# A change to a kernel

A Trainium2 kernel in Tile. Each change is traced through the code before it is run; then its result is given, and at the end why.

## The inputs

From the reference program:

~~~python
kernel_name = 'mk_adaln_d1_jaxref_r4_b07c2d'
_drawn_inputs = setup_inputs
def setup_inputs(seed: int=0):
    np.random.seed(seed)
    _w = jnp.asarray
    def _L0_attn_setup():
        import jax, jax.numpy as jnp
        import numpy as np
        B, P, D = (8, 256, 256)
        H, N = (16, 64)
        key = jax.random.key(seed)
        k1, k2, k3 = jax.random.split(key, 3)
        inputs = jax.random.normal(k1, (B, P, D), dtype=jnp.float32)
        w_qkv = jax.random.normal(k2, (H, 3, D, N), dtype=jnp.float32) * 0.05
        w_o = jax.random.normal(k3, (N * H, D), dtype=jnp.float32) * 0.05
        return {'inputs': inputs, 'w_qkv': w_qkv, 'w_o': w_o}
    _L0_attn_in = _L0_attn_setup()
    def _L0_ffn_setup():
        import jax, jax.numpy as jnp
        import numpy as np
        B, S, HID, DFF, E, K = (4, 512, 256, 1024, 8, 512)
        key = jax.random.key(seed)
        ks = jax.random.split(key, 4)
        sc_h = 1.0 / np.sqrt(HID)
        sc_f = 1.0 / np.sqrt(DFF)
        return {'x': jax.random.normal(ks[0], (B, S, HID), jnp.float32), 'router_w': jax.random.normal(ks[1], (HID, E), jnp.float32) * sc_h, 'router_b': jnp.zeros((E,), jnp.float32), 'w1': jax.random.normal(ks[2], (E, HID, DFF), jnp.float32) * sc_h, 'b1': jnp.zeros((E, DFF), jnp.float32), 'w2': jax.random.normal(ks[3], (E, DFF, HID), jnp.float32) * sc_f, 'b2': jnp.zeros((E, HID), jnp.float32)}
    _L0_ffn_in = _L0_ffn_setup()
    _L0_c = _w((lambda *s: np.random.randn(*s).astype(np.float32) * 0.05)(8, 256))
    _L0_wmod = _w((lambda *s: np.random.randn(*s).astype(np.float32) * 0.05)(256, 6 * 256) * 256 ** (-0.5))
    _d = {'L0_attn_inputs': _L0_attn_in['inputs'], 'L0_attn_w_qkv': _L0_attn_in['w_qkv'], 'L0_attn_w_o': _L0_attn_in['w_o'], 'L0_ffn_router_w': _L0_ffn_in['router_w'], 'L0_ffn_router_b': _L0_ffn_in['router_b'], 'L0_ffn_w1': _L0_ffn_in['w1'], 'L0_ffn_b1': _L0_ffn_in['b1'], 'L0_ffn_w2': _L0_ffn_in['w2'], 'L0_ffn_b2': _L0_ffn_in['b2'], 'L0_c': _L0_c, 'L0_wmod': _L0_wmod}
    _x0 = _d['L0_attn_inputs']
    _d['L0_attn_inputs'] = jax.random.normal(jax.random.fold_in(jax.random.key(seed), 1), (8, 1024, 256), dtype=_x0.dtype)
    del _x0
    return _d
def setup_inputs(seed=0):
    import zlib
    import numpy as np
    out = dict(_drawn_inputs(seed))
    spreads = {'L0_ffn_router_b': (0.0, 2.0), 'L0_ffn_b1': (0.0, 2.0), 'L0_ffn_b2': (0.0, 2.0)}
    factors = {'L0_attn_w_qkv': 3.036, 'L0_attn_w_o': 3.014}
    for name, (base, spread) in spreads.items():
        noise = np.random.default_rng([zlib.crc32(name.encode()), seed]).standard_normal(out[name].shape)
        drawn = base * np.exp(spread * noise) if base else spread * noise
        out[name] = jnp.asarray(drawn.astype(out[name].dtype))
    for name, factor in factors.items():
        out[name] = (out[name] * factor).astype(out[name].dtype)
    return out
~~~

## The kernel

This version passes the check below.

~~~python
from contextlib import ExitStack
import concourse.bass as bass
import concourse.tile as tile
from concourse import mybir
from concourse._compat import with_exitstack
from concourse.masks import make_identity, make_upper_triangular
F32 = mybir.dt.float32
BF16 = mybir.dt.bfloat16
I32 = mybir.dt.int32
AF = mybir.ActivationFunctionType
ALU = mybir.AluOpType
AX = mybir.AxisListType
PSUM = bass.MemoryType.PSUM
DRAM = bass.MemoryType.DRAM
P = 128
EPS = 1e-5
@with_exitstack
def adaln_block(
    ctx: ExitStack,
    tc: tile.TileContext,
    x: bass.AP,
    w_qkv: bass.AP,
    w_o: bass.AP,
    router_w: bass.AP,
    router_b: bass.AP,
    w1: bass.AP,
    b1: bass.AP,
    w2: bass.AP,
    b2: bass.AP,
    c: bass.AP,
    wmod: bass.AP,
    out: bass.AP,
):
    nc = tc.nc
    B, S, D = x.shape
    H, _, _, N = w_qkv.shape
    E, _, F = w1.shape
    K = 512
    KC = D // P
    NT = S // P
    NTT = B * NT
    NP = H // 2
    QB = 512
    FC = F // P
    KT = K // P
    ROW = D + E
    WIDE = ROW + D
    scale = 1.0 / N**0.5
    const = ctx.enter_context(tc.tile_pool(name="const", bufs=1))
    dram = ctx.enter_context(tc.tile_pool(name="dram", bufs=1, space=DRAM))
    ident = const.tile([P, P], F32, name="ident")
    make_identity(nc, ident)
    ones = const.tile([P, P], F32, name="ones")
    nc.gpsimd.memset(ones, 1.0)
    mhalf = const.tile([P, 1], F32, name="mhalf")
    nc.gpsimd.memset(mhalf, -0.5)
    rw = const.tile([P, KC, E], F32, name="rw")
    rb = const.tile([P, E], F32, name="rb")
    ident_b = const.tile([P, P], BF16, name="ident_b")
    nc.vector.tensor_copy(ident_b, ident)
    three = const.tile([P, P], BF16, name="three")
    nc.vector.memset(three, 0.0)
    for j in range(2):
        nc.vector.memset(three[j * N : j * N + 3, :], 1.0)
    b1_sb = const.tile([P, E, FC], F32, name="b1_sb")
    scores = const.tile([P, KT, E, NTT // KT], F32, name="scores")
    modT = const.tile([P, 2 * KC, B], F32, name="modT")
    steps_of = const.tile([P, 16, 4], I32, name="steps_of")
    mod_d = dram.tile([B, 3 * D], F32, name="mod_d")
    gb_d = dram.tile([B, D], F32, name="gb_d")
    rows_d = dram.tile([B * S, WIDE], F32, name="rows_d")
    def rstd_of(pool, mv, n, name):
        ve = pool.tile([P, n], F32, tag="ve", name=f"ve_{name}")
        nc.gpsimd.tensor_scalar(ve, mv[:, :, 1], EPS, 1.0, op0=ALU.add, op1=ALU.mult)
        rs = pool.tile([P, n], F32, tag="rs", name=f"rs_{name}")
        nc.gpsimd.tensor_tensor(rs, ve, mhalf[:, :1].to_broadcast([P, n]), ALU.pow)
        return rs
    def stats_of(pool, src, n, name):
        mv = pool.tile([P, n, nc.vector.BN_AGGR_DIM], F32, tag="mv", name=f"mv_{name}")
        for i in range(n):
            st = pool.tile([P, nc.vector.BN_STATS_DIM], F32, tag="st", name=f"st_{name}_{i}")
            nc.vector.bn_stats(st, src[:, i, :])
            nc.vector.bn_aggr(mv[:, i, :], st)
        return mv
    NSU = B * NP * 2
    PB = 16
    QH = QB // 2
    LAG = 6
    attn = ExitStack()
    wp = attn.enter_context(tc.tile_pool(name="wts", bufs=1))
    work = attn.enter_context(tc.tile_pool(name="work", bufs=2))
    small = attn.enter_context(tc.tile_pool(name="small", bufs=4))
    ps_s = attn.enter_context(tc.tile_pool(name="ps_s", bufs=2, space=PSUM))
    ps_b = attn.enter_context(tc.tile_pool(name="ps_b", bufs=1, space=PSUM))
    ps_av = attn.enter_context(tc.tile_pool(name="ps_av", bufs=1, space=PSUM))
    ps_m = attn.enter_context(tc.tile_pool(name="ps_m", bufs=1, space=PSUM))
    H0 = 4
    wqs = [wp.tile([P, KC, 3, n, N], F32, name=f"wq{i}") for i, n in enumerate((H0, H - H0))]
    wo = wp.tile([P, NP, D], F32, name="wo")
    parts_of = [wp.tile([P, 4, 2, N], BF16, name=f"parts{i}") for i in range(2)]
    def wq_of(k, a, h, n=1):
        i, h0 = (0, h) if h < H0 else (1, h - H0)
        return wqs[i][:, k, a, h0] if n == 1 else wqs[i][:, k, a, h0 : h0 + n, :]
    def wq_load(eng, i, a):
        heads = slice(0, H0) if i == 0 else slice(H0, H)
        for k in range(KC):
            eng.dma_start(
                wqs[i][:, k, a],
                w_qkv[heads, a, k * P : (k + 1) * P, :].rearrange("h p n -> p h n"),
            )
    c_sb = small.tile([B, D], F32, tag="row", name="c_sb", bufs=6)
    nc.scalar.dma_start(c_sb, c)
    wm = [work.tile([P, KC, 2 * D], F32, tag=t, name=f"wm{i}", bufs=n)
          for i, (t, n) in enumerate((("p", PB), ("ot", 2), ("ot", 2)))]
    def wm_load(eng, i):
        eng.dma_start(
            wm[i], wmod[:, 2 * i * D : 2 * (i + 1) * D].rearrange("(k p) m -> p k m", p=P)
        )
    wm_load(nc.scalar, 0)
    x_first = []
    for i in range(2):
        t = work.tile([P, NT // 2, D], F32, tag="p", name=f"x_first{i}", bufs=PB)
        nc.sync.dma_start(
            t, x[0, i * S // 2 : (i + 1) * S // 2, :].rearrange("(t p) d -> p t d", p=P)
        )
        x_first.append(t)
    def late_loads():
        for a in (2, 1, 0):
            wq_load(nc.sync, 1, a)
        for i in (1, 2):
            wm_load(nc.sync, i)
        nc.sync.dma_start(wo, w_o.rearrange("(i p) d -> p i d", p=P))
        nc.sync.dma_start(rw, router_w.rearrange("(k p) e -> p k e", p=P))
        nc.sync.dma_start(rb, router_b.rearrange("(o e) -> o e", o=1).to_broadcast([P, E]))
        nc.sync.dma_start(b1_sb, b1.rearrange("e (f p) -> p e f", p=P))
    sT = small.tile([P, KC, B], F32, tag="dq", name="sT", bufs=2)
    mod_row = []
    def mod_silu():
        pt = ps_m.tile([P, KC, B], F32, tag="mm", name="pt")
        for k in range(KC):
            nc.tensor.transpose(pt[:, k, :], c_sb[:, k * P : (k + 1) * P], ident[:B, :B])
        nc.scalar.activation(sT, pt, AF.Exp, scale=-1.0)
        nc.vector.tensor_scalar_add(sT, sT, 1.0)
        nc.vector.reciprocal(sT, sT)
        nc.vector.tensor_mul(sT, sT, pt)
    def mod_columns():
        pm = ps_av.tile([P, 2 * KC, B], F32, tag="av", name="pm")
        for m in range(2 * KC):
            for k in range(KC):
                nc.tensor.matmul(
                    pm[:, m, :], wm[0][:, k, m * P : (m + 1) * P], sT[:, k, :],
                    start=(k == 0), stop=(k == KC - 1),
                )
        nc.vector.tensor_copy(modT[:, :KC, :], pm[:, :KC, :])
        nc.vector.tensor_scalar_add(modT[:, KC:, :], pm[:, KC:, :], 1.0)
    def mod_rows(i):
        if i == 0:
            mod_row.append(work.tile([B, 4 * D], F32, tag="rb", name="mrow", bufs=1))
        mrow = mod_row[0]
        pr = ps_m.tile([B, 2 * D], F32, tag="mm", name=f"pr{i}")
        for k in range(KC):
            nc.tensor.matmul(
                pr, sT[:, k, :], wm[1 + i][:, k, :], start=(k == 0), stop=(k == KC - 1)
            )
        nc.scalar.copy(mrow[:, 2 * i * D : (2 * i + 2) * D], pr)
        if i == 0:
            return
        nc.vector.tensor_scalar_add(mrow[:, 2 * D : 3 * D], mrow[:, 2 * D : 3 * D], 1.0)
        for i in (0, 3):
            g = mrow[:, i * D : (i + 1) * D]
            sign = small.tile([B, D], F32, tag="ox", name=f"sign{i}", bufs=3)
            nc.vector.tensor_scalar(sign, g, 0.0, 2.0, op0=ALU.is_ge, op1=ALU.mult)
            size = small.tile([B, D], F32, tag="at", name=f"size{i}", bufs=2)
            nc.vector.scalar_tensor_tensor(size, g, -1.0, g, op0=ALU.mult, op1=ALU.max)
            nc.vector.tensor_scalar_max(size, size, 0.25)
            nc.vector.scalar_tensor_tensor(g, sign, -1.0, size, op0=ALU.add, op1=ALU.mult)
        nc.sync.dma_start(mod_d, mrow[:, : 3 * D])
        nc.sync.dma_start(gb_d, mrow[:, 3 * D :])
    hTs, mods, qks, vs, oTs = {}, {}, {}, {}, {}
    tops, turned, rows_of, less, probs, sums, avs = {}, {}, {}, {}, {}, {}, {}
    oT_d = [dram.tile([NP, P, S], F32, name=f"oT_d{b}") for b in range(B)]
    steps = {}
    def at(g, where, f, *args):
        steps.setdefault((g, where), []).append((f, args))
    def run(g, where):
        for f, args in steps.pop((g, where), ()):
            f(*args)
    ln_x = {}
    def bank(shape, name, start=False):
        if start:
            return ps_s.tile(shape, F32, tag="s", name=name)
        return ps_m.tile(shape, F32, tag="mm", name=name)
    def ln_load(b, t):
        ln_x[b, t] = small.tile([P, 2, D], F32, tag="lnx", name=f"lnx{b}_{t}", bufs=2)
        nc.sync.dma_start(
            ln_x[b, t], x[b, 2 * t * P : (2 * t + 2) * P, :].rearrange("(i p) d -> p i d", p=P)
        )
    def ln_stats(b, t):
        ln_x[b, t] = ln_x[b, t], stats_of(small, ln_x[b, t], 2, f"a{b}_{t}")
    def ln_first(t):
        ln_x[0, t] = x_first[t // 2][:, 2 * (t % 2) : 2 * (t % 2) + 2, :]
        ln_stats(0, t)
    def ln_norm(b, t):
        xt, mv = ln_x[b, t]
        rs = rstd_of(small, mv, 2, f"a{b}_{t}")
        for i in range(2):
            eng = nc.vector if b == 0 else nc.gpsimd
            eng.tensor_scalar(
                xt[:, i, :], xt[:, i, :], mv[:, i, 0:1], rs[:, i : i + 1],
                op0=ALU.subtract, op1=ALU.mult,
            )
    def ln_out(b, t):
        if t == 0:
            hTs[b] = work.tile([P, KC, S], F32, tag="hT", name=f"hT{b}")
        xt = ln_x.pop((b, t))[0]
        pt = bank([P, KC, 2 * P], f"ptx{b}_{t}", (b, t) in ((0, 0), (0, 1)))
        if b == 0:
            for k in range(KC):
                for i in range(2):
                    nc.tensor.transpose(
                        pt[:, k, i * P : (i + 1) * P], xt[:, i, k * P : (k + 1) * P], ident
                    )
                nc.scalar.activation(
                    hTs[b][:, k, 2 * t * P : (2 * t + 2) * P], pt[:, k, :], AF.Identity,
                    bias=modT[:, k, b : b + 1], scale=modT[:, KC + k, b : b + 1],
                )
            return
        for k in range(KC):
            for i in range(2):
                for m in range(2):
                    c0 = k * P + m * N
                    nc.tensor.matmul(
                        pt[m * N : (m + 1) * N, k, i * P : (i + 1) * P],
                        xt[:, i, c0 : c0 + N], ident, start=True, stop=True,
                    )
        for k in range(KC):
            nc.vector.tensor_scalar(
                hTs[b][:, k, 2 * t * P : (2 * t + 2) * P], pt[:, k, :],
                modT[:, KC + k, b : b + 1], modT[:, k, b : b + 1],
                op0=ALU.mult, op1=ALU.add,
            )
    def ln_task(b, t, g):
        at(g - 4, "load", ln_load, b, t)
        at(g - 2, "post", ln_stats, b, t)
        at(g - 1, "pool", ln_norm, b, t)
        at(g, "m2", ln_out, b, t)
    def qk_task(b, p, i):
        a, half = (1, i) if i < 2 else (0, i - 2)
        if half == 0:
            qks[b, p, a] = work.tile([P, S], F32, tag="qk"[a], name=f"qk{a}_{b}_{p}")
        pq = bank([P, 512], f"pq{b}_{p}_{i}", (b, p) == (0, 0) and i % 2 == 0)
        sl = slice(half * 512, half * 512 + 512)
        for k in range(KC):
            for m in range(2):
                nc.tensor.matmul(
                    pq[m * N : (m + 1) * N, :], wq_of(k, a, 2 * p + m), hTs[b][:, k, sl],
                    start=(k == 0), stop=(k == KC - 1),
                )
        if a == 0:
            nc.scalar.mul(qks[b, p, a][:, sl], pq, scale)
        else:
            nc.scalar.copy(qks[b, p, a][:, sl], pq)
    def v_task(b, g, t):
        if t == 0:
            vs[b, g] = work.tile([P, NT, 4 * N], F32, tag="v", name=f"v{b}_{g}")
        pv = ps_m.tile([P, 2, 4 * N], F32, tag="mm", name=f"pv{b}_{g}_{t}")
        for i in range(2):
            for k in range(KC):
                for m in range(2):
                    t0 = (2 * t + i) * P + m * N
                    nc.tensor.matmul(
                        pv[m * N : (m + 1) * N, i, :], hTs[b][:, k, t0 : t0 + N],
                        wq_of(k, 2, 4 * g, 4),
                        start=(k == 0), stop=(k == KC - 1),
                    )
        nc.scalar.copy(vs[b, g][:, 2 * t : 2 * t + 2, :], pv)
    def unit(u):
        return u // (2 * NP), u // 2 % NP, u % 2
    def scores_mm(u, c):
        b, p, h = unit(u)
        qt, kt = qks[b, p, 0], qks[b, p, 1]
        ps = ps_s.tile([P, 2, QB], F32, tag="s", name=f"s{u}_{c}")
        for j in range(2):
            r = slice(j * N, (j + 1) * N)
            nc.tensor.matmul(
                ps[:, j, :], kt[r, c * P : (c + 1) * P], qt[r, h * QB : (h + 1) * QB],
                start=True, stop=True,
            )
        return ps
    def scores_out(u, c, ps):
        probs[u, c] = work.tile([P, 2, QB], F32, tag="p", name=f"p{u}_{c}", bufs=PB)
        nc.scalar.copy(probs[u, c], ps)
        if c == 0:
            return
        if c == 1:
            tops[u] = work.tile([P, 2, QB], F32, tag="top", name=f"top{u}", bufs=1)
        nc.vector.tensor_tensor(tops[u], probs[u, 0] if c == 1 else tops[u], ps, ALU.max)
    def max_turn(u):
        top = tops.pop(u)
        turned[u] = ps_s.tile([P, 8, P], F32, tag="s", name=f"tt{u}")
        for j in range(2):
            for t in range(4):
                nc.tensor.transpose(
                    turned[u][:, 4 * j + t, :], top[:, j, t * P : (t + 1) * P], ident
                )
    def split_max(u):
        tt = turned.pop(u)
        nm = tt[:, :2, :8]
        nc.vector.tensor_reduce(nm[:, 0, :], tt, AX.X, ALU.max, negate=True)
        part = [
            parts_of[u % 2][:, :, :, i].rearrange("p t j -> p j t") for i in range(3)
        ]
        whole, rest = (nm[:, i, :].rearrange("p (j t) -> p j t", j=2) for i in range(2))
        nc.vector.tensor_copy(part[0], whole)
        nc.vector.tensor_sub(rest, whole, part[0])
        nc.vector.tensor_copy(part[1], rest)
        nc.vector.tensor_sub(part[2], rest, part[1])
    def max_rows(u):
        pn = ps_m.tile([P, QB], BF16, tag="mm", name=f"pn{u}")
        for t in range(4):
            for j in range(2):
                nc.tensor.transpose(
                    pn[j * N : (j + 1) * N, t * P : (t + 1) * P],
                    parts_of[u % 2][:, t, j, :], ident_b,
                )
        rows_of[u] = work.tile([P, QB], BF16, tag="nr", name=f"nr{u}")
        nc.scalar.copy(rows_of[u], pn)
    def max_spread(u):
        less[u] = ps_b.tile([P, 2, QB], F32, tag="less", name=f"less{u}")
        rows = rows_of.pop(u)
        for j in range(2):
            r = slice(j * N, (j + 1) * N)
            nc.tensor.matmul(less[u][:, j, :], three[r, :], rows[r, :], start=True, stop=True)
    def subtract(u, c):
        nc.vector.tensor_tensor(probs[u, c], probs[u, c], less[u], ALU.add)
    def exp_of(u, c):
        nc.scalar.activation(probs[u, c], probs[u, c], AF.Exp)
    def values_mm(u, c):
        b, p, h = unit(u)
        if c == 0:
            avs[u] = ps_av.tile([P, QB], F32, tag="av", name=f"av{u}")
        v, pT = vs[b, p // 2], probs[u, c]
        for j in range(2):
            hh = 2 * (p % 2) + j
            nc.tensor.matmul(
                avs[u][j * N : (j + 1) * N, :], v[:, c, hh * N : (hh + 1) * N], pT[:, j, :],
                start=(c == 0), stop=(c == NT - 1),
            )
    def values_out(u):
        b, p, h = unit(u)
        if h == 0:
            oTs[b, p] = work.tile([P, S], F32, tag="oT", name=f"oT{b}_{p}", bufs=2)
        nc.scalar.copy(oTs[b, p][:, h * QB : (h + 1) * QB], avs.pop(u))
    def add_up(u, i):
        pts = [probs.pop((u, 2 * i + k)) for k in range(2)]
        if i == 0:
            sums[u] = work.tile([P, 2, QB], F32, tag="acc", name=f"acc{u}")
            nc.gpsimd.tensor_tensor(sums[u], pts[0], pts[1], ALU.add)
        else:
            for pt in pts:
                nc.gpsimd.tensor_tensor(sums[u], sums[u], pt, ALU.add)
    den_d, rden_d = {}, {}
    at_hand = {(B - 1, p): None for p in (NP - 2, NP - 1)}
    def den_out(u):
        pd = ps_m.tile([P, QH], F32, tag="mm", name=f"pd{u}")
        den_mm(pd, sums.pop(u))
        den_store(u, pd)
    def den_mm(pd, src, start=True, stop=True):
        for j in range(2):
            for i in range(2):
                r = (2 * j + i) * 32
                nc.tensor.matmul(
                    pd[r : r + 32, :], ones[:, :32], src[:, j, i * QH : (i + 1) * QH],
                    start=start, stop=stop, tile_position=(0, r),
                )
    def den_store(u, pd):
        b, p, h = unit(u)
        den = small.tile([P, QH], F32, tag="den", name=f"den{u}", bufs=2)
        nc.scalar.copy(den, pd)
        if h == 0:
            den_d[b, p] = dram.tile([2, S], F32, name=f"den_d{b}_{p}")
        nc.sync.dma_start(
            den_d[b, p][:, h * QB : (h + 1) * QB].rearrange("j (i q) -> j i q", i=2),
            den[::32, :],
        )
    dens = {}
    def den_load(b, p):
        dens[b, p] = small.tile([P, 2 * S // P], F32, tag="dq", name=f"dq{b}_{p}", bufs=2)
        nc.sync.dma_start(
            dens[b, p], den_d.pop((b, p)).rearrange("j s -> (j s)").rearrange("(p c) -> p c", p=P)
        )
    def den_inv(b, p):
        nc.vector.reciprocal(dens[b, p], dens[b, p])
        rd = dram.tile([2, S], F32, name=f"rden_d{b}_{p}")
        nc.sync.dma_start(
            rd.rearrange("j s -> (j s)").rearrange("(p c) -> p c", p=P), dens.pop((b, p))
        )
        rden_d[b, p] = rd
    def den_spread(b, p):
        dens[b, p] = work.tile([P, S], F32, tag="rb", name=f"rb{b}_{p}", bufs=1)
        rd = rden_d.pop((b, p))
        for j in range(2):
            nc.sync.dma_start(
                dens[b, p][j * N : (j + 1) * N, :], rd[j : j + 1, :].to_broadcast([N, S])
            )
    def den_mul(b, p):
        oT = oTs.pop((b, p))
        if (b, p) == (B - 1, NP - 1):
            nc.vector.tensor_mul(oT, oT, dens.pop((b, p)))
        else:
            nc.gpsimd.tensor_tensor(oT, oT, dens.pop((b, p)), ALU.mult)
        if (b, p) in at_hand:
            at_hand[b, p] = oT
        else:
            nc.sync.dma_start(oT_d[b][p], oT)
    o_x, o_h, o_t = {}, {}, {}
    def out_load(b, t):
        if t == 0:
            mods[b] = work.tile([P, 3, D], F32, tag="mod", name=f"mod{b}", bufs=1)
            nc.sync.dma_start(
                mods[b].rearrange("p m d -> p (m d)"),
                mod_d[b : b + 1, :].to_broadcast([P, 3 * D]),
            )
        o_x[b, t] = small.tile([P, 1, D], F32, tag="ox", name=f"ox{b}_{t}", bufs=3)
        nc.sync.dma_start(o_x[b, t][:, 0, :], x[b, t * P : (t + 1) * P, :])
        o_t[b, t] = work.tile([P, NP, P], F32, tag="ot", name=f"ot{b}_{t}")
        nc.sync.dma_start(
            o_t[b, t], oT_d[b][:, :, t * P : (t + 1) * P].rearrange("n p s -> p n s")
        )
    def out_proj(pool, b, t):
        n = f"{b}_{t}"
        po = pool.tile([P, D], F32, tag="mm", name=f"po{n}")
        ot = o_t.pop((b, t))
        for p in range(NP):
            for m in range(2):
                nc.tensor.matmul(
                    po[m * N : (m + 1) * N, :], ot[:, p, m * N : (m + 1) * N], wo[:, p, :],
                    start=(p == 0), stop=(p == NP - 1),
                )
        out_add(b, t, po)
    def out_add(b, t, po):
        n = f"{b}_{t}"
        x1 = o_x[b, t]
        tmp = small.tile([P, D], F32, tag="at", name=f"at{n}", bufs=2)
        nc.vector.tensor_mul(tmp, po, mods[b][:, 0, :])
        nc.vector.tensor_add(x1[:, 0, :], x1[:, 0, :], tmp)
        nc.sync.dma_start(out[b, t * P : (t + 1) * P, :], x1[:, 0, :])
        o_h[b, t] = stats_of(small, x1, 1, f"b{n}")
    def out_norm(b, t):
        n = f"{b}_{t}"
        mv = o_h[b, t]
        rs = rstd_of(small, mv, 1, f"b{n}")
        x1 = o_x.pop((b, t))[:, 0, :]
        row = small.tile([P, ROW], F32, tag="row", name=f"row{n}", bufs=6)
        h2 = row[:, :D]
        eng = nc.vector if b == B - 1 else nc.gpsimd
        eng.tensor_scalar(h2, x1, mv[:, 0, 0:1], rs, op0=ALU.subtract, op1=ALU.mult)
        nc.gpsimd.tensor_mul(h2, h2, mods[b][:, 2, :])
        nc.gpsimd.tensor_add(h2, h2, mods[b][:, 1, :])
        o_h[b, t] = row
    def out_turn(pool, b, t, tag="mm"):
        n = f"{b}_{t}"
        pt = pool.tile([P, 2, KC, P], F32, tag=tag, name=f"pth{n}")
        for i in range(2):
            h2 = o_h[b, t + i]
            for k in range(KC):
                for m in range(2):
                    c0 = k * P + m * N
                    nc.tensor.matmul(
                        pt[m * N : (m + 1) * N, i, k, :], h2[:, c0 : c0 + N], ident,
                        start=True, stop=True,
                    )
        h2T = small.tile([P, 2, KC, P], F32, tag="h2T", name=f"h2T{n}", bufs=1)
        nc.scalar.copy(h2T, pt)
        o_x[b, t] = h2T
    def out_route(pool, b, t, tag="mm"):
        n = f"{b}_{t}"
        h2T = o_x.pop((b, t))
        pl = pool.tile([P, 2, E], F32, tag=tag, name=f"pl{n}")
        for i in range(2):
            for k in range(KC):
                for m in range(2):
                    nc.tensor.matmul(
                        pl[m * N : (m + 1) * N, i, :], h2T[:, i, k, m * N : (m + 1) * N],
                        rw[:, k, :], start=(k == 0), stop=(k == KC - 1),
                    )
        lg = small.tile([P, 2, E], F32, tag="lg", name=f"lg{n}")
        nc.vector.tensor_add(lg, pl, rb.unsqueeze(1).to_broadcast([P, 2, E]))
        nm = small.tile([P, 2], F32, tag="rnm", name=f"rnm{n}")
        nc.vector.tensor_reduce(nm, lg, AX.X, ALU.max, negate=True)
        o_x[b, t] = lg, nm
    def out_exp(b, t):
        n = f"{b}_{t}"
        lg, nm = o_x[b, t]
        ex = small.tile([P, 2, E], F32, tag="ex", name=f"ex{n}")
        for i in range(2):
            nc.scalar.activation(ex[:, i, :], lg[:, i, :], AF.Exp, bias=nm[:, i : i + 1])
        o_x[b, t] = ex
    def out_score(b, t):
        n = f"{b}_{t}"
        ex = o_x.pop((b, t))
        den = small.tile([P, 2], F32, tag="rden2", name=f"rd{n}")
        nc.vector.tensor_reduce(den, ex, AX.X, ALU.add)
        nc.vector.reciprocal(den, den)
        for i in range(2):
            row = o_h[b, t + i]
            nc.vector.tensor_scalar_mul(row[:, D:], ex[:, i, :], den[:, i : i + 1])
    def out_store(b, t):
        tt = b * NT + t
        for i in range(2):
            row = o_h.pop((b, t + i))
            ct, ci = divmod(tt + i, KT)
            nc.gpsimd.tensor_copy(scores[:, ci, :, ct], row[:, D:])
            nc.sync.dma_start(rows_d[(tt + i) * P : (tt + i + 1) * P, :ROW], row)
    def gates(b):
        nc.sync.dma_start(
            rows_d[b * S : (b + 1) * S, ROW:], gb_d[b : b + 1, :].to_broadcast([S, D])
        )
    def last_load(t):
        b = B - 1
        o_t[b, t] = work.tile([P, NP - 2, P], F32, tag="p", name=f"ot{b}_{t}", bufs=PB)
        nc.sync.dma_start(
            o_t[b, t], oT_d[b][: NP - 2, :, t * P : (t + 1) * P].rearrange("n p s -> p n s")
        )
    taken = set()
    def free_slot(g, behind=False):
        while g in taken or g % 4 == 0 or behind != (g % 4 == 3):
            g += 1
        taken.add(g)
        return g
    for t in range(NT // 2):
        at(-2 if t < 2 else -1, "m1", ln_out, 0, t)
        ln_task(1, t, free_slot(39 + 4 * t, True))
    for i, g in ((0, -2), (2, -2), (1, -1), (3, 0)):
        at(g, "m1", qk_task, 0, 0, i)
    for t, g in enumerate((-1, 0, 1)):
        at(g, "m1", v_task, 0, 0, t)
    for b in range(B):
        for p in range(NP):
            P0 = 8 * (b * NP + p)
            for i, g in enumerate((-7, -6, -5, -2)):
                if P0:
                    at(P0 + g, "m1", qk_task, b, p, i)
            if p % 2 == 0:
                for t, g in enumerate((-9, -3, -1, 5)):
                    if P0 or g > 0:
                        at(P0 + g, "m1", v_task, b, p // 2, t)
            if (b, p) == (B - 1, NP - 1):
                continue
            at(P0 + 17, "load", den_load, b, p)
            at(P0 + 18, "post", den_inv, b, p)
            at(P0 + 19, "load", den_spread, b, p)
            at(P0 + 20, "pool", den_mul, b, p)
        if b + 1 < B:
            if b + 2 < B:
                for t in range(NT // 2):
                    ln_task(b + 2, t, free_slot(64 * (b + 1) + 39 + 4 * t, True))
            for t in range(NT):
                g = free_slot(64 * (b + 1) + 19 + 4 * t, True)
                at(g - 2, "load", out_load, b, t)
                at(g, "m2", out_proj, ps_m, b, t)
                at(g + 1, "pool", out_norm, b, t)
                if t % 2:
                    g = free_slot(g + 2, True)
                    at(g, "m2", out_turn, ps_m, b, t - 1)
                    g = free_slot(g + 1)
                    at(g, "m2", out_route, ps_m, b, t - 1)
                    at(g + 1, "post", out_exp, b, t - 1)
                    at(g + 2, "post", out_score, b, t - 1)
                    at(g + 3, "pool", out_store, b, t - 1)
    for u in range(NSU):
        at(4 * u + 4, "m1", max_rows, u)
        if u < NSU - 1:
            at(4 * u + 12, "m2", den_out, u)
    for b in range(B):
        at(64 * b + 30, "load", gates, b)
    for i in range(2):
        at(2 + i, "m2", mod_rows, i)
    for t in range(NT):
        at(4 * NSU + (3 if t < NT // 2 else 4), "load", last_load, t)
    with tc.manual_schedule():
        mod_silu()
        for a in (1, 0, 2):
            wq_load(nc.scalar, 0, a)
        late_loads()
        ln_first(0)
        ln_first(1)
        ln_norm(0, 0)
        mod_columns()
        for t in range(2, NT // 2):
            ln_first(t)
            ln_norm(0, t - 1)
        ln_norm(0, NT // 2 - 1)
        for t in parts_of:
            nc.vector.memset(t, 0.0)
        nc.gpsimd.memset(steps_of, 0)
        nc.gpsimd.iota(steps_of[:, 14, :], pattern=[[1, 4]], base=0, channel_multiplier=0)
        for s in range(14):
            nc.vector.tensor_scalar(
                steps_of[:, s, :], steps_of[:, 14, :], 28 - 2 * s, None, op0=ALU.logical_shift_left
            )
        g = -2
        while g < 4 * NSU + LAG or steps:
            u, gm = divmod(g, 4)
            run(g, "load")
            if gm == 1 and 0 < u <= NSU:
                max_spread(u - 1)
            u1, gm1 = divmod(g - LAG + 1, 4)
            late = [(u1, 2 * gm1 + i) for i in range(2) if 0 <= u1 < NSU]
            for uc in late[: 1 if gm == 3 else 2]:
                subtract(*uc)
            if 0 <= u < NSU:
                for c in (2 * gm, 2 * gm + 1):
                    scores_out(u, c, scores_mm(u, c))
            if gm == 3 and late:
                subtract(*late[1])
            run(g, "m1")
            run(g, "post")
            for uc in late:
                exp_of(*uc)
            u1, gm1 = divmod(g - LAG, 4)
            if 0 <= u1 < NSU:
                for c in (2 * gm1, 2 * gm1 + 1):
                    values_mm(u1, c)
                    if u1 == NSU - 1:
                        if c == 0:
                            pd_last = ps_s.tile([P, QH], F32, tag="s", name="pd_last")
                        den_mm(pd_last, probs.pop((u1, c)), start=(c == 0), stop=(c == NT - 1))
                if gm1 == 3:
                    values_out(u1)
                if u1 < NSU - 1:
                    add_up(u1, gm1)
            if gm == 3 and 0 <= u < NSU:
                max_turn(u)
                split_max(u)
            run(g, "pool")
            run(g, "m2")
            g += 1
        b = B - 1
        den_store(NSU - 1, pd_last)
        den_load(b, NP - 1)
        den_inv(b, NP - 1)
        den_spread(b, NP - 1)
        mods[b] = work.tile([P, 3, D], F32, tag="mod", name=f"mod{b}", bufs=1)
        nc.sync.dma_start(
            mods[b].rearrange("p m d -> p (m d)"), mod_d[b : b + 1, :].to_broadcast([P, 3 * D])
        )
        for i in range(2):
            xs = work.tile([P, 4, D], F32, tag="p", name=f"xs{i}", bufs=PB)
            nc.sync.dma_start(
                xs, x[b, i * 4 * P : (i + 1) * 4 * P, :].rearrange("(t p) d -> p t d", p=P)
            )
            for t in range(4):
                o_x[b, 4 * i + t] = xs[:, t : t + 1, :]
        pos = []
        for pool, tag, n in (
            (ps_s, "s", 2), (ps_b, "less", 2), (ps_m, "mm", 1), (ps_av, "av", 1), (ps_s, "s", 2)
        ):
            po = pool.tile([P, n, 512], F32, tag=tag, name=f"po_last{len(pos)}")
            pos += [po[:, i, :D] for i in range(n)]
        def add_pair(t, p, src):
            for m in range(2):
                nc.tensor.matmul(
                    pos[t][m * N : (m + 1) * N, :], src[:, m * N : (m + 1) * N],
                    wo[:, p, :], start=(p == 0), stop=(p == NP - 1),
                )
        for t in range(NT):
            for p in range(NP - 1):
                if p < NP - 2:
                    add_pair(t, p, o_t[b, t][:, p, :])
                else:
                    add_pair(t, p, at_hand[b, p][:, t * P : (t + 1) * P])
        den_mul(b, NP - 1)
        for t in range(NT):
            add_pair(t, NP - 1, at_hand[b, NP - 1][:, t * P : (t + 1) * P])
        for s in range(NT + 5):
            if s < NT:
                out_add(b, s, pos[s])
            if 1 <= s < NT + 1:
                out_norm(b, s - 1)
            if s % 2 == 0 and 2 <= s < NT + 2:
                out_turn(*((ps_s, b, 0, "s") if s == 2 else (ps_m, b, s - 2)))
            if s % 2 and 3 <= s < NT + 3:
                out_route(ps_b, b, s - 3, tag="less")
                out_exp(b, s - 3)
            if s % 2 == 0 and 4 <= s < NT + 4:
                out_score(b, s - 4)
                out_store(b, s - 4)
    assert not steps, sorted(steps)
    attn.close()
    wts = ctx.enter_context(tc.tile_pool(name="ewts", bufs=4))
    ex_w = {}
    def load_expert(e):
        w1_sb = wts.tile([P, KC, F], F32, tag="w1", name=f"w1_{e}")
        nc.sync.dma_start(w1_sb, w1[e].rearrange("(k p) f -> p k f", p=P))
        w2_sb = wts.tile([P, FC, D], F32, tag="w2", name=f"w2_{e}")
        nc.scalar.dma_start(w2_sb, w2[e].rearrange("(f p) d -> p f d", p=P))
        ex_w[e] = w1_sb, w2_sb
    for e in range(4):
        load_expert(e)
    rt = ctx.enter_context(tc.tile_pool(name="route", bufs=1))
    C = NTT // KT
    lo = rt.tile([P, KT, E, C], I32, name="lo")
    hi = rt.tile([P, KT, E, C], I32, name="hi")
    iota_lo = rt.tile([P, P], F32, name="iota_lo")
    iota_hi = rt.tile([P, KT], F32, name="iota_hi")
    part = rt.tile([P, 1], F32, name="part")
    first = rt.tile([P, KT, C], F32, name="first")
    b2_sb = rt.tile([P, E, D], F32, name="b2_sb")
    nc.sync.dma_start(
        b2_sb.rearrange("p e d -> p (e d)"),
        b2.rearrange("(o e) d -> o (e d)", o=1).to_broadcast([P, E * D]),
    )
    with tc.tile_pool(name="search", bufs=2) as se, tc.tile_pool(
        name="pos", bufs=1
    ) as po_, tc.tile_pool(name="se_ps", bufs=2, space=PSUM) as sps, tc.tile_pool(
        name="pos_ps", bufs=1, space=PSUM
    ) as pps:
        for dst, pattern, mult in (
            (iota_lo, [[1, P]], 0), (iota_hi, [[1, KT]], 0), (part, [[0, 1]], 1),
            (first, [[P, KT], [P * KT, C]], 0),
        ):
            i = po_.tile(list(dst.shape), I32, name=f"i_{dst.name}")
            nc.gpsimd.iota(i, pattern=pattern, base=0, channel_multiplier=mult)
            nc.gpsimd.tensor_copy(dst, i)
        whole = po_.tile([P, E, C], F32, name="whole")
        nc.gpsimd.memset(whole, 1.0)
        for base, sign in ((0, 1), (C - 1, -1)):
            nc.gpsimd.affine_select(
                out=whole, in_=whole, pattern=[[-sign * C, E], [0, C]], base=base,
                channel_multiplier=sign, compare_op=ALU.is_ge, fill=0.0,
            )
        whole = whole.rearrange("p e c -> p (e c)")
        earlier = po_.tile([P, P], F32, name="earlier")
        make_upper_triangular(nc, earlier, 1.0, diag=False)
        nc.gpsimd.tensor_mul(earlier, earlier, whole)
        zeros = po_.tile([P, K], F32, name="zeros")
        nc.gpsimd.memset(zeros, 0.0)
        p_sc = pps.tile([P, KT, P], F32, name="p_sc")
        for i in range(KT):
            nc.tensor.transpose(
                p_sc[:, i, :], scores[:, i].rearrange("p e c -> p (e c)"), ident
            )
        sc = po_.tile([P, K], F32, name="sc")
        nc.vector.tensor_copy(sc, p_sc.rearrange("p i t -> p (i t)"))
        cand = se.tile([P, 4], I32, tag="cand", name="cand")
        nc.vector.tensor_copy(cand, steps_of[:, 0, :])
        for s in range(15):
            bit = 28 - 2 * s
            cnt = se.tile([P, 3], F32, tag="cnt", name=f"cnt{s}")
            for k in range(3):
                above = se.tile([P, K], F32, tag="above", name=f"above{s}_{k}")
                nc.vector.tensor_scalar(
                    above, sc, cand.bitcast(F32)[:, k + 1 : k + 2], 0.0,
                    op0=ALU.is_ge, op1=ALU.add, accum_out=cnt[:, k : k + 1],
                )
            pc = sps.tile([P, 3], F32, tag="pc", name=f"pc{s}")
            nc.tensor.matmul(pc, whole, cnt, start=True, stop=True)
            base = se.tile([P, 4], I32, tag="base", name=f"base{s}")
            nc.vector.tensor_tensor(
                base, cand[:, :1].to_broadcast([P, 4]), steps_of[:, s + 1, :], ALU.bitwise_or
            )
            ge = se.tile([P, 3], F32, tag="ge", name=f"ge{s}")
            num = se.tile([P, 1], F32, tag="num", name=f"num{s}")
            nc.vector.tensor_scalar(
                ge, pc, float(K), 0.0, op0=ALU.is_ge, op1=ALU.add, accum_out=num
            )
            inc = se.tile([P, 1], I32, tag="inc", name=f"inc{s}")
            nc.vector.tensor_scalar(inc, num, float(1 << bit), None, op0=ALU.mult)
            cand = se.tile([P, 4], I32, tag="cand", name=f"cand{s}")
            nc.vector.tensor_tensor(
                cand, base, inc.to_broadcast([P, 4]), ALU.bitwise_or
            )
        thr = cand.bitcast(F32)[:, :1]
        gt = po_.tile([P, K], F32, name="gt")
        eq = po_.tile([P, K], F32, name="eq")
        n2 = po_.tile([P, 2], F32, name="n2")
        for m, i, op in ((eq, 1, ALU.is_equal), (gt, 0, ALU.is_gt)):
            nc.vector.tensor_scalar(
                m, sc, thr, 0.0, op0=op, op1=ALU.add, accum_out=n2[:, i : i + 1]
            )
        p_n = pps.tile([P, 2], F32, name="p_n")
        nc.tensor.matmul(p_n[:, 1:2], earlier, n2[:, 1:2], start=True, stop=True)
        nc.tensor.matmul(p_n[:, 0:1], whole, n2[:, 0:1], start=True, stop=True)
        up = po_.tile([P, K], F32, name="up")
        nc.vector.tensor_tensor_scan(up, zeros, eq, 0.0, ALU.add, ALU.add)
        rest = po_.tile([P, 1], F32, name="rest")
        nc.vector.tensor_scalar(rest, p_n[:, 0:1], -1.0, float(K), op0=ALU.mult, op1=ALU.add)
        nc.vector.tensor_sub(rest, rest, p_n[:, 1:2])
        nc.vector.scalar_tensor_tensor(eq, up, rest, eq, op0=ALU.is_le, op1=ALU.mult)
        nc.vector.tensor_add(gt, gt, eq)
        nc.vector.tensor_tensor_scan(up, zeros, gt, 0.0, ALU.add, ALU.add)
        p_up = pps.tile([P, 1], F32, name="p_up")
        nc.tensor.matmul(p_up, earlier, up[:, K - 1 :], start=True, stop=True)
        off = po_.tile([P, 1], F32, name="off")
        nc.vector.tensor_copy(off, p_up)
        nc.vector.scalar_tensor_tensor(up, up, off, gt, op0=ALU.add, op1=ALU.mult)
        p_no = pps.tile([P, KT, P], F32, name="p_no")
        for i in range(KT):
            nc.tensor.transpose(p_no[:, i, :], up[:, i * P : (i + 1) * P], ident)
        slot = po_.tile([P, KT, E, C], I32, name="slot")
        nc.vector.tensor_scalar_add(
            slot, p_no.rearrange("p i (e c) -> p i e c", e=E), -1.0
        )
        nc.vector.tensor_single_scalar(lo, slot, P - 1, op=ALU.bitwise_and)
        nc.vector.tensor_single_scalar(
            hi, slot, P.bit_length() - 1, op=ALU.arith_shift_right
        )
    ew = ctx.enter_context(tc.tile_pool(name="ework", bufs=2))
    ps_ids = ctx.enter_context(tc.tile_pool(name="ps_ids", bufs=1, space=PSUM))
    ps_x = ctx.enter_context(tc.tile_pool(name="ps_x", bufs=2, space=PSUM))
    ps_h = ctx.enter_context(tc.tile_pool(name="ps_h", bufs=3, space=PSUM))
    ps_o = ctx.enter_context(tc.tile_pool(name="ps_o", bufs=2, space=PSUM))
    out_rows = out.rearrange("b s d -> (b s) d")
    chosen = {}
    def entries(e):
        at_hi = ew.tile([P, KT, C, KT], F32, tag="at_hi", name=f"at_hi{e}")
        nc.vector.tensor_tensor(
            at_hi, hi[:, :, e, :].unsqueeze(3).to_broadcast([P, KT, C, KT]),
            iota_hi.unsqueeze(1).unsqueeze(1).to_broadcast([P, KT, C, KT]), ALU.is_equal,
        )
        ids = ew.tile([P, KT, C, 2 * KT], BF16, tag="ids", name=f"ids{e}")
        nc.vector.tensor_tensor(
            ids[:, :, :, :KT], at_hi, first.unsqueeze(3).to_broadcast([P, KT, C, KT]), ALU.mult
        )
        nc.vector.tensor_scalar(ids[:, :, :, KT:], at_hi, part, None, op0=ALU.mult)
        chosen[e] = ids, ps_ids.tile([P, 2 * KT], F32, tag="pi", name=f"pi{e}")
    def choose(e, i):
        ids, pi = chosen[e]
        hot = ew.tile([P, C, P], BF16, tag="hot", name=f"hot{e}_{i}")
        nc.vector.tensor_tensor(
            hot,
            iota_lo.unsqueeze(1).to_broadcast([P, C, P]),
            lo[:, i, e, :].unsqueeze(2).to_broadcast([P, C, P]),
            ALU.is_equal,
        )
        for c_ in range(C):
            nc.tensor.matmul(
                pi, hot[:, c_, :], ids[:, i, c_, :],
                start=(i == 0 and c_ == 0), stop=(i == KT - 1 and c_ == C - 1),
            )
    def gather(e):
        pi = chosen[e][1]
        parts = ew.tile([P, 2 * KT], F32, tag="parts", name=f"parts{e}")
        nc.vector.tensor_copy(parts, pi)
        tok = ew.tile([P, KT], I32, tag="tok", name=f"tok{e}")
        nc.vector.tensor_add(tok, parts[:, :KT], parts[:, KT:])
        rows = []
        for j in range(KT):
            row = ew.tile([P, WIDE], F32, tag=f"row{j}", name=f"erow{e}_{j}")
            nc.gpsimd.indirect_dma_start(
                out=row, out_offset=None, in_=rows_d,
                in_offset=bass.IndirectOffsetOnAxis(ap=tok[:, j : j + 1], axis=0),
            )
            rows.append(row)
        chosen[e] = tok, rows
    def turn(e):
        tok, rows = chosen[e]
        xT = ew.tile([P, KC, K], F32, tag="xT", name=f"xT{e}")
        for k in range(KC):
            px = ps_x.tile([P, K], F32, tag="px", name=f"px{e}_{k}")
            for j in range(KT):
                nc.tensor.transpose(
                    px[:, j * P : (j + 1) * P], rows[j][:, k * P : (k + 1) * P], ident
                )
            nc.vector.tensor_copy(xT[:, k, :], px)
        h1 = ew.tile([P, FC, K], F32, tag="h1", name=f"h1_{e}")
        chosen[e] = tok, rows, xT, h1
    def inner(e, f):
        tok, rows, xT, h1 = chosen[e]
        ph = ps_h.tile([P, K], F32, tag="ph", name=f"ph{e}_{f}")
        for k in range(KC):
            nc.tensor.matmul(
                ph, ex_w[e][0][:, k, f * P : (f + 1) * P], xT[:, k, :],
                start=(k == 0), stop=(k == KC - 1),
            )
        nc.scalar.activation(h1[:, f, :], ph, AF.Relu, bias=b1_sb[:, e, f : f + 1])
    def outer(e, j):
        tok, rows, xT, h1 = chosen[e]
        po = ps_o.tile([P, D], F32, tag="po", name=f"peo{e}_{j}")
        for f in range(FC):
            nc.tensor.matmul(
                po, h1[:, f, j * P : (j + 1) * P], ex_w[e][1][:, f, :],
                start=(f == 0), stop=(f == FC - 1),
            )
        eo = ew.tile([P, D], F32, tag="eo", name=f"eo{e}_{j}", bufs=4)
        nc.vector.tensor_add(eo, po, b2_sb[:, e, :])
        nc.vector.scalar_tensor_tensor(
            eo, eo, rows[j][:, D + e : D + e + 1], rows[j][:, ROW:], op0=ALU.mult, op1=ALU.mult
        )
        nc.gpsimd.indirect_dma_start(
            out=out_rows,
            out_offset=bass.IndirectOffsetOnAxis(ap=tok[:, j : j + 1], axis=0),
            in_=eo, in_offset=None, compute_op=ALU.add,
        )
    with tc.manual_schedule():
        entries(0)
        for i in range(KT):
            choose(0, i)
        gather(0)
        turn(0)
        for e in range(E):
            more = e + 1 < E
            if more:
                entries(e + 1)
            for f in range(FC):
                inner(e, f)
                if more and f in (1, 3, 4, 6):
                    choose(e + 1, (1, 3, 4, 6).index(f))
            if more:
                gather(e + 1)
            for j in range(KT):
                outer(e, j)
                if more and j == 2:
                    turn(e + 1)
            if e + 4 < E:
                load_expert(e + 4)
_INS = [
    "L0_attn_inputs", "L0_attn_w_qkv", "L0_attn_w_o", "L0_ffn_router_w", "L0_ffn_router_b",
    "L0_ffn_w1", "L0_ffn_b1", "L0_ffn_w2", "L0_ffn_b2", "L0_c", "L0_wmod",
]
_OUTS = [((8, 1024, 256), "float32")]
def kernel(**inputs):
    import numpy as _np
    import concourse.bacc as _bacc
    import concourse.tile as _tile
    from concourse import mybir as _mybir
    from concourse.bass_utils import run_bass_kernel_spmd as _run
    nc = _bacc.Bacc("TRN2", target_bir_lowering=False, num_devices=1)
    arrays, args = {}, []
    for name in _INS:
        a = _np.ascontiguousarray(inputs[name])
        arrays[f"in_{name}_dram"] = a
        args.append(nc.dram_tensor(f"in_{name}_dram", a.shape, _mybir.dt.from_np(a.dtype), kind="ExternalInput").ap())
    for i, (shape, dtype) in enumerate(_OUTS):
        dt = _mybir.dt.from_np(_np.dtype(dtype))
        args.append(nc.dram_tensor(f"out_{i}_dram", shape, dt, kind="ExternalOutput").ap())
    with _tile.TileContext(nc) as tc:
        adaln_block(tc, *args)
    r = _run(nc, [arrays], core_ids=[0])
    got = tuple(r.results[0][f"out_{i}_dram"] for i in range(len(_OUTS)))
    return got[0]
~~~

## The check

Each version is built for the chip and then run in the instruction-level simulator with its race detector on. The run must end, and the outputs must be finite and agree with the reference within bounds. A version can fail by a data race, a semaphore race, a deadlock, NaN or inf, wrong values, a read of memory that it has not written, or a refusal by the build. The simulator fills memory that was never written with NaN and refuses most reads of bytes that still belong to an earlier tile. Tile gives a tile its slot at its first write; tiles of one tag take their slots in the order in which the code first writes them, while other ready work may be reordered; a deadlock over slots is found when the kernel is built.

## Change 1, to the kernel above

~~~diff
--- before.py
+++ after.py
@@ -453,8 +453,7 @@
         x1 = o_x.pop((b, t))[:, 0, :]
         row = small.tile([P, ROW], F32, tag="row", name=f"row{n}", bufs=6)
         h2 = row[:, :D]
-        eng = nc.vector if b == B - 1 else nc.gpsimd
-        eng.tensor_scalar(h2, x1, mv[:, 0, 0:1], rs, op0=ALU.subtract, op1=ALU.mult)
+        nc.gpsimd.tensor_scalar(h2, x1, mv[:, 0, 0:1], rs, op0=ALU.subtract, op1=ALU.mult)
         nc.gpsimd.tensor_mul(h2, h2, mods[b][:, 2, :])
         nc.gpsimd.tensor_add(h2, h2, mods[b][:, 1, :])
         o_h[b, t] = row
@@ -464,6 +463,9 @@
         for i in range(2):
             h2 = o_h[b, t + i]
             for k in range(KC):
+                if b == B - 1:
+                    nc.tensor.transpose(pt[:, i, k, :], h2[:, k * P : (k + 1) * P], ident)
+                    continue
                 for m in range(2):
                     c0 = k * P + m * N
                     nc.tensor.matmul(
@@ -516,6 +518,14 @@
         nc.sync.dma_start(
             rows_d[b * S : (b + 1) * S, ROW:], gb_d[b : b + 1, :].to_broadcast([S, D])
         )
+    def last_gates():
+        b = B - 1
+        mods[b] = work.tile([P, 3, D], F32, tag="mod", name=f"mod{b}", bufs=1)
+        nc.sync.dma_start(
+            mods[b].rearrange("p m d -> p (m d)"), mod_d[b : b + 1, :].to_broadcast([P, 3 * D])
+        )
+        for p in range(NP):
+            nc.gpsimd.tensor_tensor(wo[:, p, :], wo[:, p, :], mods[b][:, 0, :], ALU.mult)
     def last_load(t):
         b = B - 1
         o_t[b, t] = work.tile([P, NP - 2, P], F32, tag="p", name=f"ot{b}_{t}", bufs=PB)
@@ -576,6 +586,7 @@
         at(64 * b + 30, "load", gates, b)
     for i in range(2):
         at(2 + i, "m2", mod_rows, i)
+    at(4 * NSU + 4, "pool", last_gates)
     for t in range(NT):
         at(4 * NSU + (3 if t < NT // 2 else 4), "load", last_load, t)
     with tc.manual_schedule():
@@ -622,10 +633,6 @@
             if 0 <= u1 < NSU:
                 for c in (2 * gm1, 2 * gm1 + 1):
                     values_mm(u1, c)
-                    if u1 == NSU - 1:
-                        if c == 0:
-                            pd_last = ps_s.tile([P, QH], F32, tag="s", name="pd_last")
-                        den_mm(pd_last, probs.pop((u1, c)), start=(c == 0), stop=(c == NT - 1))
                 if gm1 == 3:
                     values_out(u1)
                 if u1 < NSU - 1:
@@ -637,14 +644,13 @@
             run(g, "m2")
             g += 1
         b = B - 1
+        pd_last = ps_m.tile([P, QH], F32, tag="mm", name="pd_last")
+        for c in range(NT):
+            den_mm(pd_last, probs.pop((NSU - 1, c)), start=(c == 0), stop=(c == NT - 1))
         den_store(NSU - 1, pd_last)
         den_load(b, NP - 1)
         den_inv(b, NP - 1)
         den_spread(b, NP - 1)
-        mods[b] = work.tile([P, 3, D], F32, tag="mod", name=f"mod{b}", bufs=1)
-        nc.sync.dma_start(
-            mods[b].rearrange("p m d -> p (m d)"), mod_d[b : b + 1, :].to_broadcast([P, 3 * D])
-        )
         for i in range(2):
             xs = work.tile([P, 4, D], F32, tag="p", name=f"xs{i}", bufs=PB)
             nc.sync.dma_start(
@@ -673,19 +679,34 @@
         den_mul(b, NP - 1)
         for t in range(NT):
             add_pair(t, NP - 1, at_hand[b, NP - 1][:, t * P : (t + 1) * P])
-        for s in range(NT + 5):
+        def last_norm(t):
+            x1 = o_x[b, t]
+            nc.vector.tensor_add(x1[:, 0, :], x1[:, 0, :], pos[t])
+            nc.sync.dma_start(out[b, t * P : (t + 1) * P, :], x1[:, 0, :])
+            mv = stats_of(small, x1, 1, f"b{b}_{t}")
+            rs = small.tile([P, 1], F32, tag="rs", name=f"rs_b{b}_{t}")
+            nc.vector.tensor_scalar(rs, mv[:, :, 1], EPS, -0.5, op0=ALU.add, op1=ALU.pow)
+            sh = small.tile([P, 1], F32, tag="ve", name=f"sh_b{b}_{t}")
+            nc.vector.scalar_tensor_tensor(
+                sh, mv[:, :, 0], -1.0, rs, op0=ALU.mult, op1=ALU.mult
+            )
+            row = small.tile([P, ROW], F32, tag="row", name=f"row{b}_{t}", bufs=6)
+            h2 = row[:, :D]
+            nc.scalar.activation(h2, x1[:, 0, :], AF.Identity, bias=sh, scale=rs)
+            nc.gpsimd.tensor_mul(h2, h2, mods[b][:, 2, :])
+            nc.gpsimd.tensor_add(h2, h2, mods[b][:, 1, :])
+            o_h[b, t] = row
+        for s in range(NT + 6):
             if s < NT:
-                out_add(b, s, pos[s])
-            if 1 <= s < NT + 1:
-                out_norm(b, s - 1)
-            if s % 2 == 0 and 2 <= s < NT + 2:
-                out_turn(*((ps_s, b, 0, "s") if s == 2 else (ps_m, b, s - 2)))
-            if s % 2 and 3 <= s < NT + 3:
-                out_route(ps_b, b, s - 3, tag="less")
-                out_exp(b, s - 3)
+                last_norm(s)
             if s % 2 == 0 and 4 <= s < NT + 4:
-                out_score(b, s - 4)
-                out_store(b, s - 4)
+                out_turn(*((ps_s, b, 0, "s") if s == 4 else (ps_m, b, s - 4)))
+                out_route(ps_b, b, s - 4, tag="less")
+            if s % 2 and 5 <= s < NT + 5:
+                out_exp(b, s - 5)
+            if s % 2 == 0 and 6 <= s < NT + 6:
+                out_score(b, s - 6)
+                out_store(b, s - 6)
     assert not steps, sorted(steps)
     attn.close()
     wts = ctx.enter_context(tc.tile_pool(name="ewts", bufs=4))
~~~

### Trace

**Step 1. The hunks in order.**
- `out_norm`: the subtract/mult moves to `nc.gpsimd` for every batch.
- `out_turn`: for `b == B - 1` one fp32 transpose per (i, k) replaces two half matmuls into `pt`, tag "mm" or "s".
- `last_gates`: new. It allocates `mods[7]` (tag "mod", bufs=1), loads it on sync, and multiplies `wo` in place on gpsimd.
- Scheduling: `last_gates` goes at 4*NSU+4, "pool".
- `pd_last` moves from `ps_s` tag "s" inside the loop to `ps_m` tag "mm" after it, so `probs[(127, c)]` live longer.
- The old `mods[b]` load in the tail is removed.
- `last_norm` replaces `out_add` and `out_norm` in the tail. It uses tags "mv", "st", "rs", "ve" and "row" (bufs=6).
- The tail loop runs `NT + 6` trips, with turn and route at s-4, exp at s-5, score and store at s-6.

**Step 2. `out_norm` on gpsimd.** The tail no longer calls it, and the main loop calls it only for b ≤ 6, where gpsimd was already chosen. Nothing changes.

**Step 3. The transposes.** `h2[:, k*P:(k+1)*P]` is [128,128] fp32, and so is the output `pt[:, i, k, :]`. The value is h2's block transposed, which the two half matmuls against `ident` also produced. `pt` has 2·2·128 = 512 fp32, one bank. TensorE writes PSUM, and an fp32 transpose keeps its dtype. The form is legal and the values agree.

**Step 4. Does `last_gates` overwrite `mods[6]` or `wo` too early?** NSU = 8·8·2 = 128, so it runs at g = 516. For b = 6 the projections start from free_slot(467), taking only g%4 == 3. The slots are 467, 471, turn 475, 479, 483, turn 487, 491, 495, turn 499, 503, 507, turn 511. The last `out_proj` is at 507 and the last `out_norm` at 508; route is at 513 and store at 516 "pool". That store and `den_mul(7, 6)` (496+20 = 516) were appended before `last_gates`, so they run first. The "mod" slot is therefore released earlier in the order, and every read of unscaled `wo` precedes the multiply. The multiply scales output column d by gate d, the same on all partitions, so (o·wo)·gate equals o·(wo·gate). All operands are SBUF, legal for gpsimd. `mods[7][:, 1]` and `[:, 2]` are written by the same DMA before `last_norm` reads them.

**Step 5. Does `pd_last` keep "p" slots too long?** Unit 127's eight probs are written at g = 508 to 511. With 16 slots, the eight `last_load` tiles at 515 and 516 follow and take unit 126's slots, whose last `add_up` is at 504+3+6 = 513. The two `xs` tiles then need slots of unit 127. The `den_mm` loop that reads those probs stands before `xs` in the code. `add_up` never pops u = 127, so all eight keys still exist. `pd_last` in "mm" follows `den_out(126)` at 516, whose bank `den_store` has emptied; the "mm" `po_last2` waits on the copy in `den_store(NSU - 1, pd_last)`. This place closes.

**Step 6. PSUM in the tail.** `pos[0..1]` are in "s", `pos[2..3]` in "less", `pos[4]` in "mm", `pos[5]` in "av", `pos[6..7]` in the other "s". At s = 4 the turn takes "s" after `last_norm(1)` and the route takes "less" after `last_norm(3)`. At s = 6 the turn takes "mm" after `last_norm(4)`. All those reads are earlier in the code.

**Step 7. Operands of `last_norm`.** The add has one PSUM input. `rs` and `sh` are [P, 1], written by vector before ScalarE reads them. Identity with pointer bias and scale is the form `ln_out` uses, and (x − mean)·rs equals x·rs + sh. For `ALU.pow` on VectorE the Trainium skill does not say; only a gpsimd pow is in the passing code. That leaves a small doubt.

**Step 8. Are six "row" slots enough?** `last_norm(s)` is the first statement of a trip and makes one row, first written by `nc.scalar.activation(h2, ...)`. A row's last accesses are in `out_score` and `out_store`.
- s = 0 to 3: rows 0 to 3; no store.
- s = 4: row 4, then turn(0) and route(0).
- s = 5: row 5, then exp(0). Six rows are live, and none has been stored.
- s = 6: `last_norm(6)` wants row 6. Row 0 is still owed `nc.vector.tensor_scalar_mul(row[:, D:], ...)`, `nc.gpsimd.tensor_copy(scores[...], row[:, D:])` and the DMA to `rows_d`. All of these come from `out_score(b, 0)` and `out_store(b, 0)` at the bottom of the same trip.

So seven rows are needed with `bufs=6`. The old loop made row s-1 and stored s-4 and s-3 at even s: at s = 4 rows 0 to 3 existed before the first store, well within six.

**Step 9. Does the wait for row 6 close a cycle?** The tail is inside `tc.manual_schedule()`, whose name says that instructions keep the written order.
- GpSimd: `tensor_mul(h2, ...)` of row 6 stands before the `tensor_copy` of `out_store(b, 0)`. The mul needs row 6's activation, that needs row 0's release, and that needs the later copy. A cycle.
- ScalarE and VectorE: the activation for row 6 stands before `nc.scalar.copy(h2T, pt)` of turn(2). Route(2)'s vector add needs that copy and stands before `out_score(b, 0)` on VectorE, which row 0's release needs. A second cycle.

Each engine's queue is in order for ScalarE and VectorE, as the Trainium skill's PSUM page says of their FIFOs, so nothing overtakes at run time. Only a scheduler free to lift the stores over `last_norm(6)` would escape: out_score(0) needs just ex(0), which exists from s = 5.

**Step 10. Remaining places.** `h2T` (bufs=1) of turn(2) follows route(0), its reader. "lg", "ex" and "rnm" hold at most two pairs in four slots. "ve" and "rs" turn over per activation. After the loop, `o_h` and `steps` are empty.

**Step 11. Weighing.** Step 8's count is exact and recurs in every build that keeps the written order: row 6 asks for a slot that only later instructions give back. The slot deadlock would be met at build time, before any value is computed. The remaining doubts are `pow` on VectorE and whether the scheduler may move the stores ahead. The forecast is a deadlock over tag "row".

Verdict before the run: it deadlocks (chance of passing: 9 in 100).

### Result

The version deadlocked.

~~~text
DeadlockException: Deadlock detected!
Tile row7_6_24297 (needed by I-24298, InstActivation from kernel.py::695) is waiting for a slot of tag 'row' of pool 'small' (bufs=6); all of that tag's slots are held by row7_0_24190, row7_1_24204, row7_2_24218, row7_3_24232, row7_4_24246, row7_5_24280.
If the tiles on a line above must be live at the same time, raise bufs= for their tag or give some of them another tag.
  line 959, in kernel: with _tile.TileContext(nc) as tc:
~~~

## Trying a fix

Step 8 found this fault: at s = 6, row7_6 asks tag 'row' (bufs=6) for a seventh slot while row7_0 to row7_5 hold all six. A repair must place out_score(b, 0) and out_store(b, 0) before last_norm(6); ex(0) exists since s = 5.

~~~diff
--- before.py
+++ after.py
@@ -698,4 +698,7 @@
             o_h[b, t] = row
         for s in range(NT + 6):
+            if s % 2 == 0 and 6 <= s < NT + 6:
+                out_score(b, s - 6)
+                out_store(b, s - 6)
             if s < NT:
                 last_norm(s)
@@ -705,7 +708,4 @@
             if s % 2 and 5 <= s < NT + 5:
                 out_exp(b, s - 5)
-            if s % 2 == 0 and 6 <= s < NT + 6:
-                out_score(b, s - 6)
-                out_store(b, s - 6)
     assert not steps, sorted(steps)
     attn.close()
~~~

Rows 0 and 1 are now stored before row 6 is written, so rows 6 and 7 reuse their slots and at most six are live. VectorE and GpSimd reach those stores without work from last_norm(6), and no memory is added. What remains is what the deadlock hid: pow on VectorE, and rounding from the scaled wo and the x·rs + sh form, which could move a token across the router's threshold. Chance of passing: 85 in 100.

The patched version was refused by the build.

~~~text
DOES NOT COMPILE: (TensorScalarPtr: I-24187)Source Kernel "kernel:"File "kernel.py",line 688 [INTERNAL_ERROR] [NCC_IXCG864] ISA check failed
 6# 0x000055826D5B359B in bin/walrus_driver
[cut]
~~~

### A second try, on top of the first

The run shows the slot deadlock over tag 'row' gone; a fault it hid now shows. The build refuses I-24187, a TensorScalarPtr, with NCC_IXCG864, "ISA check failed", at line 688. The deadlock message put the InstActivation of row7_6 at line 695; counting seven lines back in last_norm gives nc.vector.tensor_scalar(rs, mv[:, :, 1], EPS, -0.5, op0=ALU.add, op1=ALU.pow). The change brought it in, and step 7 had doubted it. Every other pow here is a gpsimd tensor_tensor in rstd_of, so the op on this engine is the likely offence; the trace below the message is cut. A repair has to supply the same (variance + EPS) to the power -0.5 from a form the build accepts. rstd_of gives exactly that, with mhalf as exponent, and leaves sh and the ScalarE norm as the change wants them.

~~~diff
--- before.py
+++ after.py
@@ -685,6 +685,5 @@
             nc.sync.dma_start(out[b, t * P : (t + 1) * P, :], x1[:, 0, :])
             mv = stats_of(small, x1, 1, f"b{b}_{t}")
-            rs = small.tile([P, 1], F32, tag="rs", name=f"rs_b{b}_{t}")
-            nc.vector.tensor_scalar(rs, mv[:, :, 1], EPS, -0.5, op0=ALU.add, op1=ALU.pow)
+            rs = rstd_of(small, mv, 1, f"b{b}_{t}")
             sh = small.tile([P, 1], F32, tag="ve", name=f"sh_b{b}_{t}")
             nc.vector.scalar_tensor_tensor(
~~~

rstd_of with n = 1 is the call out_norm makes in the passing kernel, so its two GpSimd instructions should build. Tag "ve" now serves two tiles a trip in four slots; a slot is needed again two trips later, after its readers in code order, so no cycle forms. GpSimd computes rs before its multiply of row. The risks left are another refusal behind this one and values near the router's threshold. Chance of passing: 88 in 100.

The patched version passed the check.

The patched version passed the check; it was not run on a chip. The patch cures both faults for the check. It gives up `pow` on VectorE, so `rs` takes two GpSimd instructions, and row 6's activation now waits for row 0's store. "A repair must place" is too strong: the deadlock message itself names two other ways, a larger `bufs=` or another tag for some of the tiles; neither was run. The `rstd_of` hunk ran only together with the reordering.

## Why change 1 failed

Two rules decide, one for each fault. The first is that a tag has `bufs` slots and its tiles are first written in code order, as the check's statement gives it; a tile must not ask for a slot that is given back only by instructions held behind its first write, be it in that write's own in-order queue or in another queue behind an instruction that waits for that write. Before the change, the tail made four rows before its first store, which protected the six slots.

The second fault was hidden, because the deadlock stopped the build earlier. Its rule is that an op must be one that the build's ISA check accepts on the engine and in the instruction form that issue it. Here VectorE's `tensor_scalar` with `op0=ALU.add` and `op1=ALU.pow` was refused, and the same power as a gpsimd `tensor_tensor` was accepted. Whether the engine, the pair of ops or the operands offend, no run separated. Before the change, `rstd_of` made every such power on gpsimd.

On a chip. The build stops while the instructions are being ordered, so no program exists and nothing reaches a chip.

The trace in hindsight. Steps 8 and 9 decided the first fault, and both hold. Step 9 read the fixed order from the name `manual_schedule()`, a guess; the message shows that the stores were not lifted over row 6's activation. Step 7's doubt about `ALU.pow` on VectorE was the second fault: the build refused that instruction once the deadlock was gone, so "a small doubt" weighed it too lightly. Step 5 misnames one tile: with `name=f"po_last{len(pos)}"` the "mm" tile is `po_last4`, and `po_last2` is the "less" tile; its argument about the "mm" bank is not affected. The conclusions of steps 3 to 6 (the transposes, the `wo` scaling, the "p" slots, the tail banks) are borne out, as the patched version keeps those lines and passes.

To carry over. When a software-pipelined loop under a manual schedule has its stages moved to later trips, recount per tag how many tiles are made before the first one's last access is written, and compare that with `bufs`, counting the tile made at the top of the trip that frees the first. When an op also moves to another engine or instruction form, look for that same form in code that passes: a deadlock met earlier in the build can hide its refusal.
